# A change to a kernel

A Trainium2 kernel in raw Bass. Each change is traced through the code before it is run; then its result is given, and at the end why.

## The inputs

From the reference program:

~~~python
kernel_name = 'mk_vit_tower_d2_tok_img768_r4_58d432'
~~~

The reference program's inputs, by name, type and shape:

~~~text
x: float32 [64, 3, 224, 224]
L0_tok_W: float32 [192, 768]
L0_tok_b: float32 [192]
L0_attn_ln_w: float32 [192]
L0_attn_w_comp: float32 [192, 128]
L0_attn_w_qkv: float32 [128, 576]
L0_attn_w_reso: float32 [128, 48]
L0_attn_qn_w: float32 [16]
L0_attn_kn_w: float32 [16]
L0_attn_w_outgate: float32 [128, 192]
L0_attn_head_decay: float32 [12]
L0_attn_temperature: float32 [1]
L0_attn_w_proj: float32 [192, 192]
L0_attn_memn_w: float32 [192]
L0_attn_ffn_ln_w: float32 [192]
L0_attn_w1: float32 [192, 512]
L0_attn_w2: float32 [192, 512]
L0_attn_w3: float32 [512, 192]
L0_ffn_ln1_g: float32 [192]
L0_ffn_ln1_b: float32 [192]
L0_ffn_W1: float32 [768, 192]
L0_ffn_b1: float32 [768]
L0_ffn_ln2_g: float32 [768]
L0_ffn_ln2_b: float32 [768]
L0_ffn_W2: float32 [192, 768]
L0_ffn_b2: float32 [192]
L0_ffn_sparsity: float32 []
L1_attn_Wq: float32 [192, 192]
L1_attn_bq: float32 [192]
L1_attn_Wk: float32 [192, 192]
L1_attn_bk: float32 [192]
L1_attn_Wv: float32 [192, 192]
L1_attn_bv: float32 [192]
L1_attn_Wout: float32 [192, 192]
L1_attn_bout: float32 [192]
L1_ffn_w1: float32 [768, 192]
L1_ffn_b1: float32 [768]
L1_ffn_alpha_w1: float32 [768]
L1_ffn_alpha_a1: float32 [192]
L1_ffn_w2: float32 [192, 768]
L1_ffn_b2: float32 [192]
L1_ffn_alpha_w2: float32 [192]
L1_ffn_alpha_a2: float32 [768]
~~~

## The kernel

This version passes the check below. Parts that the changes do not touch are left out, as marked.

~~~python
from contextlib import ExitStack
import numpy as np
import concourse.bass as bass
from concourse import mybir
F32 = mybir.dt.float32
BF16 = mybir.dt.bfloat16
I32 = mybir.dt.int32
ALU = mybir.AluOpType
ACT = mybir.ActivationFunctionType
X = mybir.AxisListType.X
IMAGES, CHANNELS, SIDE, GRID = 64, 3, 224, 14
PATCH = SIDE // GRID
TOKENS = GRID * GRID
D = 192
KT = 2
KP = D // KT
PIX = CHANNELS * PATCH * PATCH
PIX_T = PIX // 128
H, DH = 12, 16
CH = TOKENS // 2
LAT = 128
GH = 512
GJ = GH // 128
HID = 768
HJ = HID // 128
HG = H // 4
EPS_LN, EPS_RMS = 1e-5, 1e-6
ROUND = 1.5 * 2.0 ** 23
QN, QP = -8.0, 7.0
N_W = D * HID
TILES = IMAGES * TOKENS // 128
GROUP, GROUP_C, GROUP_P = 448, 4, 112
GROUPS = IMAGES * TOKENS // GROUP
FC = 128
FLAT = 2 * FC
FLATS = IMAGES * TOKENS // FLAT
ROW = 4 * DH + 2 * H + 1
SEARCHED = 32
def reuse(eng, done, n, bufs=2):
    if isinstance(n, int) and n <= bufs:
        return
    eng.wait_ge(done, n - bufs)
def landed(n, buf, dmas=1):
    return (n + (1 - buf)) * (8 * dmas)
class Steps:
    def __init__(self, sem):
        self.sem, self.count = sem, 0
    def begin(self, eng):
        eng.sem_clear(self.sem)
        self.count = 0
    def mark(self, ins):
        self.count += 1
        ins.then_inc(self.sem, 1)
    def wait(self, eng):
        eng.wait_ge(self.sem, self.count)
    def link(self, eng, ins):
        self.mark(ins)
        self.wait(eng)
def pipeline(eng, items, stages, body):
    first = stages + 1
    end = items - (items - first) % 2
    def peeled(step):
        body(*[(step - k + 1, (step - k) % 2) if 0 <= step - k < items else None for k in range(stages)])
    for step in range(first):
        peeled(step)
    with eng.Fori(first, end - 1, 2) as it:
        for u in range(2):
            body(*[(eng.snap(it + (u - k + 1)), (first + u - k) % 2) for k in range(stages)])
    for step in range(end, items + stages - 1):
        peeled(step)
def pipeline_in_two(eng, items, stages, turn, body):
    first = stages + 1
    turn += (turn - first) % 2
    end = items - (items - first) % 2
    def peeled(step):
        body(*[(step - k + 1, (step - k) % 2) if 0 <= step - k < items else None for k in range(stages)],
             step < turn)
    for step in range(first):
        peeled(step)
    for lo, hi, early in ((first, turn, True), (turn, end, False)):
        with eng.Fori(lo, hi - 1, 2) as it:
            for u in range(2):
                body(*[(eng.snap(it + (u - k + 1)), (lo + u - k) % 2) for k in range(stages)], early)
    for step in range(end, items + stages - 1):
        peeled(step)
def unrolled(items, stages, body):
    for step in range(items + stages - 1):
        body(*[(step - k + 1, (step - k) % 2) if 0 <= step - k < items else None for k in range(stages)])
def of_parity(items, p):
    return (items + 1 - p) // 2
def image_runs(first, count, pieces):
    runs = []
    while count:
        image, at = first // TOKENS, first % TOKENS
        n = min(count, TOKENS - at)
        runs.append((image, at, n))
        first, count = first + n, count - n
    while len(runs) < pieces:
        i = max(range(len(runs)), key=lambda k: runs[k][2])
        image, at, n = runs[i]
        runs[i:i + 1] = [(image, at, n // 2), (image, at + n // 2, n - n // 2)]
    return runs
def build(nc, t, out, phases=4):
    ctx = ExitStack()
    def sem(name):
        return nc.alloc_semaphore(name)
    def psum(name):
        return ctx.enter_context(nc.psum_tensor(name, [128, 512], F32))
    with ctx:
        bank = [psum(f"bank{i}") for i in range(8)]
        scratch = [nc.dram_tensor(f"residual_{i}", (IMAGES, TOKENS, D), F32, kind="Internal").ap()
# ... lines 112 to 126 left out
COS = [1.0, -1 / 2, 1 / 24, -1 / 720, 1 / 40320, -1 / 3628800, 1 / 479001600, -1 / 87178291200]
PHASES = 4
class Quantile:
    def __init__(self, nc, ctx, sem):
        def sb(name, shape, dt=F32):
            return ctx.enter_context(nc.sbuf_tensor(name, shape, dt))
# ... lines 133 to 144 left out
def phase_a(nc, t, dst, bank, sem, stored, quant):
    with ExitStack() as ctx:
        def sb(name, shape, dt=F32):
            return ctx.enter_context(nc.sbuf_tensor("a_" + name, shape, dt))
        def s(name):
            return sem("a_" + name)
        C, N2 = 2, FLAT
        ident = sb("ident", [128, 128])
        w_tok = sb("w_tok", [128, PIX_T, D])
        b_tok = sb("b_tok", [FC, D])
        w_comp = sb("w_comp", [KP, KT, LAT])
        w_lat = sb("w_lat", [LAT, 3 * D + 4 * H + D])
        w_proj = sb("w_proj", [KP, KT, D])
        w_gu = sb("w_gu", [KP, KT, 2, GH])
        w_down = sb("w_down", [128, GJ, D])
        col = sb("col", [KP, 3, KT])
        rope_cs = sb("rope_cs", [CH, C, 2, DH])
        row = sb("row", [CH, C, ROW])
# ... lines 163 to 177 left out
        half_temp = sb("half_temp", [FC, 1])
        minus_one = sb("minus_one", [FC, 1])
        power = sb("power", [128, 2 * H])
        eps = sb("eps", [128, 4, 2 * H])
        pixels = sb("pixels", [128, 2, PIX_T, N2])
        h = sb("h", [FC, 2, C, D])
        stats = sb("stats", [FC, C, 6])
        mv = sb("mv", [FC, 2, C, 2])
        r_ln = sb("r_ln", [FC, 2, C])
        r_rms = sb("r_rms", [FC, 2, C])
        r_both = sb("r_both", [FC, 2, C])
        x0 = sb("x0", [FC, 2, C, D])
        xn = sb("xn", [FC, C, D])
        xn_t = sb("xn_t", [KP, KT, N2])
        lat_tanh = sb("lat_tanh", [LAT, N2])
        lat = sb("lat", [LAT, N2])
        qk_sq = sb("qk_sq", [FC, C, 2 * D])
        qk_ms = sb("qk_ms", [FC, C, 2 * H])
        qk_r = sb("qk_r", [FC, 2, C * 2 * H])
        qk_i = sb("qk_i", [FC, C * 2 * H], I32)
        qk_n = sb("qk_n", [FC, C, 2 * H, DH])
        qk_c = sb("qk_c", [FC, C, 2 * H, DH])
        qk_s = sb("qk_s", [FC, C, 2 * H, DH])
        qk_x = sb("qk_x", [FC, C, 2 * H, DH])
        qk_e = sb("qk_e", [FC, C, 2 * H, DH])
        qk_f = sb("qk_f", [FC, 2, C, 2 * H, 2 * DH])
        reso = sb("reso", [FC, C, H, 4])
        gate_tanh = sb("gate_tanh", [FC, C, D])
        out_gate = sb("out_gate", [FC, 2, C, D])
        v_raw = sb("v_raw", [FC, C, H, DH])
        gate = sb("gate", [FC, 10, C * H])
        v_f = sb("v_f", [FC, 2, C, H, 2 * DH])
        qk_t = sb("qk_t", [128, 2, C, 2, HG, FC])
        scores = sb("scores", [FC, C, H, FC])
        state = sb("state", [128, 2, C, H, 2 * DH])
        sums_t = sb("sums_t", [128, C, HG * FC])
        den = sb("den", [FC, 2, C * H])
        o = sb("o", [FC, C, D])
        junk = sb("junk", [FC, 4, D])
        o_ms = sb("o_ms", [FC, C])
        o_r = sb("o_r", [FC, C])
        o_t = sb("o_t", [KP, KT, N2])
        attn = sb("attn", [FC, C, D])
        x1 = sb("x1", [FC, C, D])
        h_x0 = sb("h_x0", [FC, 2, C, D])
        h_x1 = sb("h_x1", [FC, 2, C, D])
        x_ms = sb("x_ms", [FC, C])
        x_r = sb("x_r", [FC, C])
        xf = sb("xf", [FC, C, D])
        xf_t = sb("xf_t", [KP, KT, N2])
        up_tanh = sb("up_tanh", [128, GJ, N2])
        up_silu = sb("up_silu", [128, GJ, N2])
        gated = sb("gated", [128, GJ, N2])
        h_new = sb("h_new", [FC, 2, C, D])
        def two_chunks(b):
            return b[:, 0:2 * D].rearrange("p (c d) -> p c d", c=C)
        tok_p, wp_p, down_p = two_chunks(bank[0]), two_chunks(bank[0]), two_chunks(bank[6])
        sum_p = bank[0][:, 2 * D:2 * D + 2]
        lat_p = bank[1][:LAT, 0:N2]
        kv_p = bank[1][:, 0:C * HG * 4 * (DH + 1)].rearrange("p (c g x) -> p c g x", c=C, g=HG)
        sums_p = [bank[1][:, 0:HG * FC], bank[0][:, 0:HG * FC]]
        xt_p = bank[1][:KP, 0:KT * N2].rearrange("p (k n) -> p k n", k=KT)
        qkr_p, vg_p = [bank[2], bank[4]], [bank[3], bank[5]]
        qt_p, kt_p = [bank[2], bank[4]], [bank[3], bank[5]]
        gu_p = [bank[6], bank[7]]
        constants = s("constants_loaded")
        prepped = s("constants_prepared")
        pixels_in = [s(f"pixels_loaded_{i}") for i in range(2)]
        tok_done = s("tokens_embedded")
        h_ready = s("h_ready")
        mv_ready = s("ln_stats")
        ln_scaled = s("ln_scales")
        xn_ready = s("xn_ready")
        xt_done = s("xn_transposed")
        xt_copied = s("xn_t_ready")
        lat_done = s("latent_projected")
        lat_tanhed = s("latent_tanh")
        lat_ready = s("latent_ready")
        proj_done = s("latent_outputs")
        act_read = s("latent_outputs_read_by_act")
        sq_ready = s("qk_squares")
        scaled = s("qk_scales")
        qkn_ready = s("qk_normed")
        gate_ready = s("out_gate_ready")
        qkc_ready = s("qk_cos_part")
        qks_ready = s("qk_sin_part")
        rope_ready = s("qk_rotated")
        exp_ready = s("qk_exp")
        qkf_ready = s("qk_features")
        vf_ready = s("v_weighted")
        qkt_done = s("qk_transposed")
        qkt_copied = s("qk_t_ready")
        st_done = s("scores_done")
        st_masked = s("scores_masked")
        kv_done = s("state_summed")
        kv_masked = s("state_ready")
        sums_done = s("attention_sums_by_feature")
        sums_copied = s("attention_sums_in_sbuf")
# ... lines 276 to 278 left out
        or_ready = s("o_scales")
        ot_done = s("o_transposed")
        ot_copied = s("o_t_ready")
        wp_done = s("o_projected")
        attn_ready = s("attention_gated")
        x1_ready = s("x1_ready")
        hx0_ready = s("h_plus_x0")
        x1_squared = s("x1_square_sums")
        xr_ready = s("x1_scales")
        hx_ready = s("h_plus_x1")
        xf_ready = s("xf_ready")
        xft_done = s("xf_transposed")
        xft_copied = s("xf_t_ready")
        gu_done = s("gate_up_done")
        gu_tanhed = s("up_tanh")
        silu_ready = s("up_silu")
        gated_ready = s("gated_ready")
        down_done = s("down_done")
        hn_ready = s("h_new_ready")
        amp_ready = s("gate_amplitude")
        base_tanhed = s("base_gate_tanh")
        steps_p = Steps(s("steps_on_gpsimd"))
        steps_v = Steps(s("steps_on_vector"))
        prep_d = s("decay_on_vector")
        prep_p = s("prepare_on_gpsimd")
        prep_v = s("prepare_on_vector")
        prep_a = s("prepare_on_scalar")
        row_ready = s("position_rows_ready")
        row_stored = s("position_rows_stored")
# ... lines 308 to 312 left out
        row_table = nc.dram_tensor("a_position_rows", (2, TOKENS, ROW), F32, kind="Internal").ap()
        window = row_table.rearrange("r l x -> (r l) x")
        loads = [
            (ident[:], t["ident"]), (w_tok[:], t["w_tok"]), (b_tok[:], t["tok_b"].partition_broadcast(FC)),
            (w_comp[:], t["w_comp"]), (w_lat[:], t["w_lat"]), (w_proj[:], t["w_proj"]),
            (w_gu[:], t["w_gu"]), (w_down[:], t["w_down"]),
            (col[:, 0, :], t["ln_w"].rearrange("(k p) -> p k", p=KP)),
            (col[:, 1, :], t["memn_w"].rearrange("(k p) -> p k", p=KP)),
            (col[:, 2, :], t["ffn_ln_w"].rearrange("(k p) -> p k", p=KP)),
            (rope_cs[:], t["rope"]),
            (qk_w[:, 0, :], t["qn_w"].partition_broadcast(CH)),
# ... lines 324 to 368 left out
        def _(pe):
            def transpose4(to, of):
                for c in range(C):
                    for k in range(KT):
                        last = pe.transpose(to[:, k, c * FC:(c + 1) * FC], of[:, c, k * KP:(k + 1) * KP], ident[:])
                return last
            def gate_up(n, j):
                for part in range(2):
                    for k in range(KT):
                        last = pe.matmul(gu_p[j % 2][:, part * N2:(part + 1) * N2],
                                         w_gu[:, k, part, j * 128:(j + 1) * 128], xf_t[:, k, :],
                                         start=(k == 0), stop=(k == KT - 1))
                last.then_inc(gu_done, 1)
            def all_scores(n, p, c):
                for j in range(4):
                    if c:
                        pe.wait_ge(st_masked, (n - 1) * 8 + j + 1)
                    for g in range(HG):
                        r = slice(32 * j, 32 * j + DH)
                        last = pe.matmul(bank[4 + j][:, g * FC:(g + 1) * FC],
                                         qk_t[r, p, c, 1, g, :], qk_t[r, p, c, 0, g, :], start=True, stop=True)
                    last.then_inc(st_done, 1)
            def project(c):
                pe.matmul(qkr_p[c][:, 0:432], lat[:, c * FC:(c + 1) * FC], w_lat[:, 0:432], start=True, stop=True)
                pe.matmul(vg_p[c][:, 0:384], lat[:, c * FC:(c + 1) * FC], w_lat[:, 432:816],
                          start=True, stop=True).then_inc(proj_done, 1)
            def attend(n, p, c):
                for g in range(HG):
                    for j in range(4):
                        pe.matmul(sums_p[c][32 * j:32 * j + 32, g * FC:(g + 1) * FC], v_f[:, p, c, 4 * g + j, :],
                                  scores[:, c, j * HG + g, :], start=(g == 0), stop=False, skip_group_check=True)
                for g in range(HG):
                    last = pe.matmul(sums_p[c][:, g * FC:(g + 1) * FC],
                                     state[:, p, c, 4 * g:4 * g + 4, :].rearrange("p a b -> p (a b)"),
                                     qk_t[:, p, c, 0, g, :], start=False, stop=True, skip_group_check=True)
                last.then_inc(sums_done, 1)
            def by_token(n, c):
                pe.wait_ge(sums_copied, (n - 1) * 2 + c + 1)
                for g in range(HG):
                    last = pe.transpose(sums_p[c][:, g * FC:(g + 1) * FC], sums_t[:, c, g * FC:(g + 1) * FC], ident[:])
                return last
            def body(s0, s1, s2, s3, early):
                if s0:
                    n, p = s0
                    pe.wait_ge(pixels_in[p], landed(n, p, 3))
                    reuse(pe, h_ready, n, 1)
                    reuse(pe, attn_ready, n, 3)
                    if not early:
                        pe.wait_ge(quant.kept, SEARCHED)
# ... lines 418 to 426 left out
                if s1:
                    n, p = s1
                    pe.wait_ge(xt_copied, n)
                    for k in range(KT):
                        last = pe.matmul(lat_p, w_comp[:, k, :], xn_t[:, k, :], start=(k == 0), stop=(k == KT - 1))
                    last.then_inc(lat_done, 1)
                if s2:
# ... lines 434 to 436 left out
                if s1:
                    pe.wait_ge(lat_ready, s1[0])
                    project(0)
                if s2:
# ... lines 441 to 477 left out
                if s3:
                    n, p = s3
                    pe.wait_ge(gated_ready, (n - 1) * GJ + 1)
                    gate_up(n, 2)
                if s2:
# ... lines 483 to 485 left out
                if s3:
                    n, p = s3
                    pe.wait_ge(gated_ready, (n - 1) * GJ + 2)
                    gate_up(n, 3)
                if s2:
                    n, p = s2
                    pe.wait_ge(ot_copied, n)
                    if s0:
                        pe.wait_ge(h_ready, s0[0])
                    for c in range(C):
                        for k in range(KT):
                            last = pe.matmul(wp_p[:, c, :], o_t[:, k, c * FC:(c + 1) * FC], w_proj[:, k, :],
                                             start=(k == 0), stop=(k == KT - 1))
                    last.then_inc(wp_done, 1)
                if s0:
                    n, p = s0
                    pe.wait_ge(xn_ready, n * 2)
                    transpose4(xt_p, xn).then_inc(xt_done, 1)
                if s1:
                    n, p = s1
                    pe.wait_ge(act_read, n * 2)
                    pe.wait_ge(gate_ready, n * 2)
                    for c in range(C):
                        pe.wait_ge(inner_ready, (n - 1) * 2 + c + 1)
                        for part, to in enumerate((qt_p[c], kt_p[c])):
                            for g in range(HG):
                                last = pe.transpose(to[:, g * FC:(g + 1) * FC],
                                                    qk_f[:, p, c, part * H + 4 * g:part * H + 4 * g + 4, :]
                                                    .rearrange("p a b -> p (a b)"), ident[:])
                            last.then_inc(qkt_done, 1)
                if s3 and early:
                    pe.wait_ge(quant.counted, s3[0])
                    if s2:
                        pe.wait_ge(attn_ready, s2[0])
                    pe.matmul(sum_p, quant.ones[:], quant.counts[:], start=True, stop=True).then_inc(quant.summed, 1)
                if s3:
                    n, p = s3
                    pe.wait_ge(gated_ready, n * GJ)
                    for c in range(C):
                        for j in range(GJ):
                            last = pe.matmul(down_p[:, c, :], gated[:, j, c * FC:(c + 1) * FC], w_down[:, j, :],
                                             start=(j == 0), stop=(j == GJ - 1))
                    last.then_inc(down_done, 1)
                if s2:
# ... lines 530 to 532 left out
                        pe.wait_ge(xt_copied, s0[0])
                    transpose4(xt_p, xf).then_inc(xft_done, 1)
            pe.wait_ge(prepped, 2)
            pipeline_in_two(pe, FLATS, 4, SEARCHED + 3, body)
        @block.scalar
        def _(act):
            act.wait_ge(constants, 16 * len(loads))
            nc.scalar.activation(decay[:, 1, :], decay[:, 0, :], ACT.Exp, scale=-1.0).then_inc(prep_a, 1)
            act.wait_ge(prep_v, 1)
            nc.scalar.activation(decay[:, 0, :], decay[:, 1, :], ACT.Ln).then_inc(prep_a, 1)
            act.wait_ge(prep_a, 2)
            for c in range(C):
                nc.scalar.activation(df[:, c, :], decay[:, 0, :], ACT.Exp, scale=position[:, c:c + 1])\
                    .then_inc(prep_a, 1)
            nc.scalar.mul(w_lat[:], w_lat[:], 0.5).then_inc(prep_a, 1)
            nc.scalar.mul(w_down[:], w_down[:], 0.5).then_inc(prep_a, 1)
            act.wait_ge(prep_a, 6)
            nc.scalar.mul(half_temp[:], half_temp[:], 0.5).then_inc(prepped, 1)
            def tanh_up(n, j):
                act.wait_ge(gu_done, (n - 1) * GJ + j + 1)
                nc.scalar.activation(up_tanh[:, j, :], gu_p[j % 2][:, 0:N2], ACT.Tanh, scale=0.5)\
                    .then_inc(gu_tanhed, 1)
            def copy_sums(n, c):
                act.wait_ge(sums_done, (n - 1) * 2 + c + 1)
                nc.scalar.copy(sums_t[:, c, :], sums_p[c]).then_inc(sums_copied, 1)
            def body(s0, s1, s2, s3):
                if s1:
                    n, p = s1
                    act.wait_ge(lat_done, n)
                    nc.scalar.activation(lat_tanh[:], lat_p, ACT.Tanh, scale=0.5).then_inc(lat_tanhed, 1)
                    reuse(act, vf_ready, n, 1)
                    for c in range(C):
                        act.wait_ge(proj_done, (n - 1) * 2 + c + 1)
                        nc.scalar.activation(qk_sq[:, c, :], qkr_p[c][:, 0:384], ACT.Square).then_inc(sq_ready, 1)
                        nc.scalar.activation(gate_tanh[:, c, :], vg_p[c][:, D:2 * D], ACT.Tanh, scale=0.5)
                        nc.scalar.activation(reso[:, c].rearrange("p h f -> p (h f)"), qkr_p[c][:, 384:432],
                                             ACT.Tanh, scale=0.5)
                        nc.scalar.copy(v_raw[:, c].rearrange("p h e -> p (h e)"), vg_p[c][:, 0:D])\
                            .then_inc(act_read, 1)
                if s2:
                    copy_sums(s2[0], 0)
                if s3:
                    tanh_up(s3[0], 0)
                if s2:
                    copy_sums(s2[0], 1)
                if s3:
                    tanh_up(s3[0], 1)
                if s2:
                    n, p = s2
                    act.wait_ge(o_ready, n)
                    for c in range(C):
                        last = nc.scalar.activation(junk[:, c], o[:, c, :], ACT.Square, accum_out=o_ms[:, c:c + 1])
                    last.then_inc(o_squared, 1)
                if s2:
                    act.wait_ge(ot_done, s2[0])
                    nc.scalar.copy(o_t[:], xt_p).then_inc(ot_copied, 1)
                if s3:
                    tanh_up(s3[0], 2)
                if s1:
                    n, p = s1
                    for c in range(C):
                        act.wait_ge(rope_ready, (n - 1) * 2 + c + 1)
                        nc.scalar.activation(qk_e[:, c], qk_x[:, c], ACT.Exp, bias=minus_one[:, 0:1]).then_inc(exp_ready, 1)
                if s3:
                    tanh_up(s3[0], 3)
                if s1:
                    n, p = s1
                    act.wait_ge(marked, n)
                    for c in range(C):
                        act.wait_ge(qkf_ready, (n - 1) * 2 + c + 1)
                        for part in range(2):
                            f = qk_f[:, p, c, part * H:part * H + H, :]
                            last = nc.scalar.activation(f[:, :, DH:2 * DH], f[:, :, 0:DH], ACT.Copy,
                                                        scale=marks[:, p, part, c:c + 1])
                        last.then_inc(inner_ready, 1)
                if s2:
                    n, p = s2
                    act.wait_ge(x1_ready, n)
                    for c in range(C):
# ... lines 612 to 617 left out
                if s2:
                    n, p = s2
                    act.wait_ge(xr_ready, n)
                    for c in range(C):
                        last = nc.scalar.activation(xf[:, c, :], x1[:, c, :], ACT.Copy, scale=x_r[:, c:c + 1])
                    last.then_inc(xf_ready, 1)
                if s1:
# ... lines 625 to 631 left out
                    act.wait_ge(amp_ready, n)
                    nc.scalar.activation(gate[:, 8, :], gate[:, 7, :], ACT.Tanh, scale=half_temp[:, 0:1])\
                        .then_inc(base_tanhed, 1)
                if s2:
# ... lines 636 to 639 left out
        def _(pool):
            ts, tt = nc.gpsimd.tensor_scalar, nc.gpsimd.tensor_tensor
            def body(s0, s1, s2, s3):
# ... lines 643 to 663 left out
                G = [gate[:, i, :] for i in range(10)]
                if s1:
                    n, p = s1
                    pool.wait_ge(act_read, n * 2)
                    link(tt(G[1], f[:, :, 1], f[:, :, 3], ALU.subtract))
                    link(ts(G[0], f[:, :, 0], 0.5, 0.5, ALU.mult, ALU.add))
# ... lines 670 to 676 left out
                def cos_part(n, p, c):
                    pool.wait_ge(qkn_ready, (n - 1) * 2 + c + 1)
                    for part in range(2):
                        hs = slice(part * H, part * H + H)
                        last = tt(qk_c[:, c, hs, :], qk_n[:, c, hs, :],
                                  rows_in[:, p, c, part * DH:(part + 1) * DH].unsqueeze(1)
                                  .broadcast_to([FC, H, DH]), ALU.mult)
                    last.then_inc(qkc_ready, 1)
# ... lines 685 to 734 left out
        def _(dve):
            ts, tt, stt = nc.vector.tensor_scalar, nc.vector.tensor_tensor, nc.vector.scalar_tensor_tensor
            done = [0]
            def prep(ins):
                done[0] += 1
                ins.then_inc(prep_v, 1)
                dve.wait_ge(prep_v, done[0])
            dve.wait_ge(constants, 16 * len(loads))
            dve.wait_ge(prep_a, 1)
            exp_v = decay[:, 1, :]
            nc.vector.tensor_scalar(exp_v, exp_v, 1.0, None, ALU.add).then_inc(prep_d, 1)
# ... lines 746 to 751 left out
            prep(ts(decay[:, 2, :], exp_v, -1.0, 1.0, ALU.mult, ALU.add))
            dve.wait_ge(prep_a, 4)
            cos = [row[:, :, part * DH:(part + 1) * DH] for part in range(2)]
            sin = [row[:, :, (2 + part) * DH:(3 + part) * DH] for part in range(2)]
# ... lines 756 to 764 left out
                def w(lo, hi):
                    return qk_w[:, part, lo:hi].unsqueeze(1).broadcast_to([CH, C, hi - lo])
                prep(tt(cos[part], rope_cs[:, :, 0, :], w(0, 16), ALU.mult))
                prep(tt(sin[part][:, :, 0:8], rope_cs[:, :, 1, 0:8], w(8, 16), ALU.mult))
                prep(tt(sin[part][:, :, 8:16], rope_cs[:, :, 1, 8:16], w(0, 8), ALU.mult))
            ts(row[:, :, 0:4 * DH], row[:, :, 0:4 * DH], 4.0, None, ALU.mult).then_inc(row_ready, 1)
            dve.wait_ge(prep_p, 13)
            prep(ts(causal[:], line[:, 0:FC], lane[:, 0:1], None, ALU.is_ge))
            for j in range(4):
                r = slice(32 * j, 32 * j + 32)
                prep(ts(diag[r].rearrange("p a b -> p (a b)"), diag[r].rearrange("p a b -> p (a b)"),
                        lane[r, 0:1], float(32 * j + DH) - 0.5, ALU.mult, ALU.is_gt))
            prep(nc.vector.memset(quant.found[:], 0))
            for k in range(KT):
                prep(ts(w_comp[:, k, :], w_comp[:, k, :], col[:, 0, k:k + 1], None, ALU.mult))
                prep(ts(w_proj[:, k, :], w_proj[:, k, :], col[:, 1, k:k + 1], 0.5 * D ** 0.5, ALU.mult, ALU.mult))
                prep(ts(w_gu[:, k].rearrange("p a b -> p (a b)"), w_gu[:, k].rearrange("p a b -> p (a b)"),
                        col[:, 2, k:k + 1], D ** 0.5, ALU.mult, ALU.mult))
            rank = quant.rank
            prep(ts(rank[:, 0:1], rank[:, 0:1], float(N_W - 1), None, ALU.mult))
            prep(ts(rank[:, 1:2], rank[:, 0:1], 2.0 ** 23, -2.0 ** 23, ALU.add, ALU.add))
            prep(tt(rank[:, 2:3], rank[:, 1:2], rank[:, 0:1], ALU.is_gt))
            prep(tt(rank[:, 1:2], rank[:, 1:2], rank[:, 2:3], ALU.subtract))
            prep(tt(rank[:, 2:3], rank[:, 0:1], rank[:, 1:2], ALU.subtract))
            prep(stt(quant.absw[:], quant.absw[:], -1.0, quant.absw[:], ALU.mult, ALU.max))
            prep(nc.vector.memset(quant.bit[:], 1 << 30))
            nc.vector.memset(quant.keep[:], 0).then_inc(prepped, 1)
            def square_sums(n, c):
                dve.wait_ge(sq_ready, (n - 1) * 2 + c + 1)
                last = nc.vector.tensor_reduce(qk_ms[:, c, :], qk_sq[:, c, :].rearrange("p (n e) -> p n e", e=DH),
                                               X, ALU.add)
                return last
            def gated_ffn(n, j):
                dve.wait_ge(gu_tanhed, (n - 1) * GJ + j + 1)
                stt(up_silu[:, j, :], up_tanh[:, j, :], 1.0, gu_p[j % 2][:, 0:N2], ALU.add, ALU.mult)\
                    .then_inc(silu_ready, 1)
                dve.wait_ge(silu_ready, (n - 1) * GJ + j + 1)
                tt(gated[:, j, :], up_silu[:, j, :], gu_p[j % 2][:, N2:2 * N2], ALU.mult)\
                    .then_inc(gated_ready, 1)
            def norm_x(n, p, c):
                dve.wait_ge(ln_scaled, n)
                ts(xn[:, c, :], h[:, p, c, :], mv[:, p, c, 0:1], r_both[:, p, c:c + 1],
                   ALU.subtract, ALU.mult).then_inc(xn_ready, 1)
            def body(s0, s1, s2, s3, early):
                link = lambda ins: steps_v.link(dve, ins)
                steps_v.begin(dve)
                if s3 and early:
                    reuse(dve, quant.kept, s3[0], 1)
                    link(tt(quant.trial[:], quant.found[:], quant.bit[:], ALU.bitwise_or))
                    for m in range(2):
                        last = ts(quant.below[:, m, :], quant.absw[:, m, :], quant.trial[:, m:m + 1].bitcast(F32), None,
                                  ALU.is_lt, ALU.add, accum_out=quant.counts[:, m:m + 1])
                    last.then_inc(quant.counted, 1)
                if s0:
                    n, p = s0
                    dve.wait_ge(tok_done, n)
                    reuse(dve, hx0_ready, n)
                    tt(h[:, p], tok_p, b_tok[:].unsqueeze(1).broadcast_to([FC, C, D]), ALU.add).then_inc(h_ready, 1)
                if s1:
                    n, p = s1
                    dve.wait_ge(lat_tanhed, n)
                    stt(lat[:], lat_tanh[:], 1.0, lat_p, ALU.add, ALU.mult).then_inc(lat_ready, 1)
                if s0:
                    n, p = s0
                    dve.wait_ge(h_ready, n)
                    for c in range(C):
                        last = nc.vector.bn_stats(stats[:, c, :], h[:, p, c, :])
                    link(last)
                    for c in range(C):
                        last = nc.vector.bn_aggr(mv[:, p, c, :], stats[:, c, :])
                    last.then_inc(mv_ready, 1)
                if s2:
                    n, p = s2
                    dve.wait_ge(mask_ready, n * 2)
                    for c in range(C):
                        for j in range(4):
# ... lines 841 to 851 left out
                    added = [kv[:, c].rearrange("p g (a b) -> p (g a) b", b=DH + 1) for c in range(C)]
                    link(stt(held[1], held[0], marks[:, p, 2, 0:1], added[0], ALU.mult, ALU.add))
                    stt(held[2], held[1], marks[:, p, 2, 1:2], added[1], ALU.mult, ALU.add).then_inc(state_ready, 1)
                if s1:
                    n, p = s1
                    dve.wait_ge(rows_loaded[p], landed(n, p, 4))
                    for c in range(C):
                        stt(mask[:, p, c, :], at_query[:, p, c, :], rows_in[:, p, c, ROW - 1:ROW], causal[:],
                            ALU.is_ge, ALU.mult).then_inc(mask_ready, 1)
                    reuse(dve, inner_ready, n * 2, 4)
# ... lines 862 to 870 left out
                    link(ts(ms, ms, DH * EPS_RMS, None, ALU.add))
                    steps_v.mark(ts(qk_i[:], ms.bitcast(I32), 1, None, ALU.logical_shift_right))
                if s0:
                    norm_x(*s0, 0)
                if s1:
                    steps_v.wait(dve)
                    steps_v.mark(ts(r.bitcast(I32), qk_i[:], -1, 0x5f3759df, ALU.mult, ALU.add))
                if s0:
                    norm_x(*s0, 1)
                if s1:
                    steps_v.wait(dve)
                    for step in range(3):
                        link(tt(half, ms, r, ALU.mult))
                        steps_v.mark(stt(half, half, -0.5, r, ALU.mult, ALU.mult))
                        if step < C:
                            dve.wait_ge(act_read, (n - 1) * 2 + step + 1)
                            stt(out_gate[:, p, step, :], gate_tanh[:, step, :], 1.0, vg_p[step][:, D:2 * D],
                                ALU.add, ALU.mult).then_inc(gate_ready, 1)
                        steps_v.wait(dve)
                        link(stt(r, half, 1.5, r, ALU.add, ALU.mult))
                    for c in range(C):
                        tt(qk_n[:, c], qkr_p[c][:, 0:2 * D].rearrange("p (n e) -> p n e", e=DH),
                           r[:, c * 2 * H:(c + 1) * 2 * H].unsqueeze(2).broadcast_to([FC, 2 * H, DH]),
                           ALU.mult).then_inc(qkn_ready, 1)
                if s3:
                    gated_ffn(s3[0], 0)
                if s1:
                    for c in range(C):
                        dve.wait_ge(qkn_ready, (n - 1) * 2 + c + 1)
                        qn = qk_n[:, c].rearrange("p (t h) e -> p t h e", t=2)
                        qs = qk_s[:, c].rearrange("p (t h) e -> p t h e", t=2)
                        for a, b in ((0, 8), (8, 0)):
                            sin = rows_in[:, p, c, 2 * DH:4 * DH].rearrange("p (t e) -> p t e", t=2)[:, :, a:a + 8]
                            last = tt(qs[:, :, :, a:a + 8], qn[:, :, :, b:b + 8],
                                      sin.unsqueeze(2).broadcast_to([FC, 2, H, 8]), ALU.mult)
                        last.then_inc(qks_ready, 1)
# ... lines 907 to 921 left out
                if s1:
                    n, p = s1
                    for c in range(C):
                        dve.wait_ge(qks_ready, (n - 1) * 2 + c + 1)
                        dve.wait_ge(qkc_ready, (n - 1) * 2 + c + 1)
                        stt(qk_x[:, c], qk_c[:, c], 1.0, qk_s[:, c], ALU.add, ALU.add).then_inc(rope_ready, 1)
                if s3:
                    gated_ffn(s3[0], 2)
                if s1:
                    n, p = s1
                    for c in range(C):
                        dve.wait_ge(exp_ready, (n - 1) * 2 + c + 1)
                        stt(qk_f[:, p, c, :, 0:DH], qk_e[:, c], 1.0, qk_x[:, c], ALU.min, ALU.max).then_inc(qkf_ready, 1)
                if s3:
                    gated_ffn(s3[0], 3)
                if s2:
                    n, p = s2
                    dve.wait_ge(wp_done, n)
                    dve.wait_ge(or_ready, n)
                    reuse(dve, hx_ready, n, 1)
                    for c in range(C):
                        last = stt(attn[:, c, :], wp_p[:, c, :], o_r[:, c:c + 1], out_gate[:, p, c, :],
                                   ALU.mult, ALU.mult)
                    last.then_inc(attn_ready, 1)
                    dve.wait_ge(attn_ready, n)
                    dve.wait_ge(hx0_ready, n)
                    tt(x1[:], x0[:, p], attn[:], ALU.add).then_inc(x1_ready, 1)
                if s3 and early:
                    dve.wait_ge(quant.summed, s3[0])
                    link(ts(quant.keep[:], sum_p, quant.rank[:, 1:2], None, ALU.is_le))
                    link(tt(quant.keep[:], quant.keep[:], quant.bit[:], ALU.mult))
                    tt(quant.found[:], quant.found[:], quant.keep[:], ALU.bitwise_or).then_inc(quant.kept, 1)
                    link(ts(quant.bit[:], quant.bit[:], 1, None, ALU.logical_shift_right))
                if s3:
# ... lines 956 to 962 left out
def phase_b(nc, t, src, dst, bank, sem, arrived, stored, quant):
    with ExitStack() as ctx:
        def sb(name, shape, dt=F32):
            return ctx.enter_context(nc.sbuf_tensor("b_" + name, shape, dt))
        def s(name):
            return sem("b_" + name)
        HALF = HID // 2
# ... lines 970 to 985 left out
        th = sb("thresholds", [128, 8])
        scale = sb("scale", [128, 2])
        h_in = sb("h_in", [128, 2, D])
        stats = sb("stats", [128, 6])
# ... lines 990 to 1056 left out
            def body(s0, s1, s2, s3, s4):
                if s0:
                    n, p = s0
                    reuse(sp, y_ready, n)
                    reuse(sp, hb_ready, n)
                    sp.dma_start(h_in[:, p], src_t[n - 1]).then_inc(h_loaded[p], 16)
                if s4:
                    n, p = s4
                    sp.wait_ge(hn_ready, n)
                    sp.dma_start(dst_t[n - 1], h_new[:, p]).then_inc(stored[p], 16)
# ... lines 1067 to 1082 left out
            def up(n, p, half):
                if not (isinstance(n, int) and n == 1):
                    pe.wait_ge(z_ready, (n - 1) * 2)
                for k in range(KT):
                    last = pe.matmul(up_p[half], y_t[:, p, k, :], w1[:, k, half * HALF:(half + 1) * HALF],
                                     start=(k == 0), stop=(k == KT - 1))
                last.then_inc(up_done, 1)
# ... lines 1090 to 1121 left out
            def gelus(n, p, half):
                act.wait_ge(z_ready, (n - 1) * 2 + half + 1)
                hs = slice(half * HALF, (half + 1) * HALF)
                nc.scalar.activation(gelu[:, p, hs], z[:, hs], ACT.Gelu_apprx_tanh).then_inc(gelu_ready, 1)
# ... lines 1126 to 1180 left out
        def _(dve):
            ts, tt, stt = nc.vector.tensor_scalar, nc.vector.tensor_tensor, nc.vector.scalar_tensor_tensor
            prep_v.begin(dve)
            def prep(ins):
                prep_v.link(dve, ins)
# ... lines 1186 to 1199 left out
            prep(ts(th[:, 0:2], bank[0][:, 0:2], th[:, 7:8], None, ALU.is_le))
            prep(ts(scale[:], bank[0][:, 2:4], 1.0 / N_W, None, ALU.mult))
            prep(ts(least[:, 2:4], least[:, 2:4], -1.0, None, ALU.mult))
            prep(tt(th[:, 2:4], th[:, 0:2], least[:, 2:4], ALU.mult))
# ... lines 1204 to 1207 left out
            prep(ts(th[:, 2:4], th[:, 2:4], rank[:, 2:3], None, ALU.mult))
            prep(stt(th[:, 2:4], found, th[:, 6:7], th[:, 2:4], ALU.mult, ALU.add))
            prep(ts(th[:, 4:6], th[:, 2:4], -1.0, None, ALU.mult))
            dve.wait_ge(constants, 16 * len(loads))
            for w, low, m, P in ((w1, w1_low, 0, KP), (w2, w2_low, 1, 128)):
                prep(ts(low[:], w[:], th[:P, 4 + m:5 + m], None, ALU.is_lt))
                prep(stt(w[:].rearrange("p a b -> p (a b)"), w[:].rearrange("p a b -> p (a b)"), th[:P, 2 + m:3 + m],
                         low[:].rearrange("p a b -> p (a b)"), ALU.is_gt, ALU.subtract))
                prep(ts(w[:], w[:], scale[:P, m:m + 1], None, ALU.mult))
            for k in range(KT):
                prep(ts(beta1[:, k, :], quant.ones[:KP, :], gb1[:, 1, k:k + 1], None, ALU.mult))
# ... lines 1219 to 1231 left out
            def bias(n, half):
                hs = slice(half * HALF, (half + 1) * HALF)
                dve.wait_ge(up_done, (n - 1) * 2 + half + 1)
                tt(z[:, hs], up_p[half], b1[:, hs], ALU.add).then_inc(z_ready, 1)
# ... lines 1236 to 1274 left out
def phase_c(nc, t, src, dst, bank, sem, arrived, stored):
    with ExitStack() as ctx:
        def sb(name, shape, dt=F32):
            return ctx.enter_context(nc.sbuf_tensor("c_" + name, shape, dt))
        def s(name):
            return sem("c_" + name)
        S = IMAGES
        B = 2
        PAIRS = H // 2
# ... lines 1284 to 1357 left out
        def rows_of(dram, n, b):
            return dram.rearrange("i (t b) d -> t b i d", b=B)[n - 1, b]
# ... lines 1360 to 1390 left out
            def project_v(n, p, o):
                for b in range(B):
                    for k in range(KT):
                        last = pe.matmul(v_p[64 * o:64 * o + 64, b * 96:(b + 1) * 96],
                                         y_t[:, p, k, 64 * b:64 * b + 64], w_v[:, k, o, :],
                                         start=(k == 0), stop=(k == KT - 1))
                return last
            def project_qk(n, p, w, to, done):
                for g in range(HG):
                    for k in range(KT):
                        last = pe.matmul(to[:, g * 128:(g + 1) * 128], w[:, k, g, :], y_t[:, p, k, :],
                                         start=(k == 0), stop=(k == KT - 1))
                last.then_inc(done, 1)
# ... lines 1404 to 1476 left out
        def _(act):
            def body(s0, s1, s2, s3, s4):
# ... lines 1479 to 1482 left out
                if s1:
# ... lines 1484 to 1487 left out
                    for g in range(HG):
                        last = nc.scalar.activation(q_t[:, p, g, :], q_p[:, g * 128:(g + 1) * 128], ACT.Identity,
                                                    bias=b_qk[:, 0, g:g + 1], scale=DH ** -0.5)
                    last.then_inc(q_ready, 1)
                if s2:
# ... lines 1493 to 1521 left out
            def body(s0, s1, s2, s3, s4):
                if s0:
                    n, p = s0
                    steps_p.begin(pool)
                    pool.wait_ge(mv_ready, n)
                    steps_p.link(pool, tt(r[:, p:p + 1], mv[:, p, 1:2], eps[:], ALU.add))
                    tt(r[:, p:p + 1], r[:, p:p + 1], power[:], ALU.pow).then_inc(r_ready, 1)
                if s4:
                    n, p = s4
                    pool.wait_ge(res_loaded[p], landed(n, p, B))
                    reuse(pool, hn_ready, n, 1)
                    tt(h_b[:], h_res[:, p], b_out[:], ALU.add).then_inc(hb_ready, 1)
# ... lines 1534 to 1600 left out
def phase_d(nc, t, src, dst, bank, sem, arrived, stored):
    with ExitStack() as ctx:
        def sb(name, shape, dt=F32):
            return ctx.enter_context(nc.sbuf_tensor("d_" + name, shape, dt))
        def s(name):
            return sem("d_" + name)
        C, P = GROUP_C, GROUP_P
# ... lines 1608 to 1737 left out
        def _(act):
            act.wait_ge(prepped, 1)
            def body(s0, s1, s2, s3):
                if s2:
# ... lines 1742 to 1744 left out
                    for j in range(HJ):
                        act.wait_ge(up_done, (n - 1) * HJ + j + 1)
                        nc.scalar.activation(g[:, p, j, :], bank[1 + j % 4][:, 0:GROUP], ACT.Gelu,
                                             bias=cols[:, 1, j:j + 1], scale=cols[:, 0, j:j + 1]).then_inc(gelu_ready, 1)
                        if j % 3 == 2:
                            G = g[:, p, j - 2:j + 1, :]
                            act.wait_ge(gelu_ready, (n - 1) * HJ + j + 1)
                            nc.scalar.activation(G, G, ACT.Identity, bias=levels[:, 2:3], scale=means[:, 3:4])\
                                .then_inc(scaled, 1)
                if s1:
# ... lines 1755 to 1789 left out
        def _(dve):
            ts, tt = nc.vector.tensor_scalar, nc.vector.tensor_tensor
            prep_v.begin(dve)
            def prep(ins):
                prep_v.link(dve, ins)
# ... lines 1795 to 1818 left out
            def clip(n, p, half):
                G = g[:, p, 3 * half:3 * half + 3, :]
                dve.wait_ge(scaled, (n - 1) * 2 + half + 1)
                ts(G, G, levels[:, 0:1], levels[:, 1:2], ALU.min, ALU.max).then_inc(clipped, 1)
# ... lines 1823 to 1875 left out
def rows(w, p):
    w = np.asarray(w)
    return np.ascontiguousarray(w.reshape(-1, p, w.shape[1]).transpose(1, 0, 2))
def padded_heads(w):
    w = w.reshape(HG, 4, DH, -1)
    w = np.concatenate([w, np.zeros_like(w)], 2).reshape(HG, 128, -1)
    if w.shape[2] == 1:
        return w.transpose(2, 1, 0)
    return w.transpose(2, 0, 1).reshape(KT, KP, HG, 128).transpose(1, 0, 2, 3)
def kernel(**inputs):
# ... lines 1886 to 1892 left out
    arrays = {
        "pixels": pixels,
        "w_tok": rows(a["L0_tok_W"].T, 128), "tok_b": a["L0_tok_b"],
        "w_comp": rows(a[at + "w_comp"], KP),
        "w_lat": np.concatenate([a[at + "w_qkv"][:, :2 * D], a[at + "w_reso"], a[at + "w_qkv"][:, 2 * D:],
                                 a[at + "w_outgate"]], 1),
        "w_proj": rows(a[at + "w_proj"], KP),
        "w_gu": np.stack([rows(a[at + "w1"], KP), rows(a[at + "w2"], KP)], 2),
        "w_down": rows(a[at + "w3"], 128),
        "ln_w": a[at + "ln_w"], "qn_w": a[at + "qn_w"], "kn_w": a[at + "kn_w"],
        "head_decay": a[at + "head_decay"], "temperature": a[at + "temperature"],
# ... lines 1904 to 1923 left out
    t = {k: nc.dram_tensor(k, v.shape, mybir.dt.from_np(v.dtype), kind="ExternalInput").ap()
         for k, v in arrays.items()}
    out = nc.dram_tensor("out", (IMAGES, TOKENS, D), F32, kind="ExternalOutput").ap()
# ... lines 1927 to 1930 left out
~~~

## The check

Each version is built for the chip and then run in the instruction-level simulator with its race detector on. The run must end, and the outputs must be finite and agree with the reference within bounds. A version can fail by a data race, a semaphore race, a deadlock, NaN or inf, wrong values, a read of memory that it has not written, or a refusal by the build. The simulator fills memory that was never written with NaN and refuses most reads of bytes that still belong to an earlier tile.

## Change 1, to the kernel above

~~~diff
--- before.py
+++ after.py
@@ -189,7 +189,6 @@
         x0 = sb("x0", [FC, 2, C, D])
         xn = sb("xn", [FC, C, D])
         xn_t = sb("xn_t", [KP, KT, N2])
-        lat_tanh = sb("lat_tanh", [LAT, N2])
         lat = sb("lat", [LAT, N2])
         qk_sq = sb("qk_sq", [FC, C, 2 * D])
         qk_ms = sb("qk_ms", [FC, C, 2 * H])
@@ -202,7 +201,6 @@
         qk_e = sb("qk_e", [FC, C, 2 * H, DH])
         qk_f = sb("qk_f", [FC, 2, C, 2 * H, 2 * DH])
         reso = sb("reso", [FC, C, H, 4])
-        gate_tanh = sb("gate_tanh", [FC, C, D])
         out_gate = sb("out_gate", [FC, 2, C, D])
         v_raw = sb("v_raw", [FC, C, H, DH])
         gate = sb("gate", [FC, 10, C * H])
@@ -225,7 +223,6 @@
         x_r = sb("x_r", [FC, C])
         xf = sb("xf", [FC, C, D])
         xf_t = sb("xf_t", [KP, KT, N2])
-        up_tanh = sb("up_tanh", [128, GJ, N2])
         up_silu = sb("up_silu", [128, GJ, N2])
         gated = sb("gated", [128, GJ, N2])
         h_new = sb("h_new", [FC, 2, C, D])
@@ -251,14 +248,12 @@
         xt_done = s("xn_transposed")
         xt_copied = s("xn_t_ready")
         lat_done = s("latent_projected")
-        lat_tanhed = s("latent_tanh")
         lat_ready = s("latent_ready")
         proj_done = s("latent_outputs")
         act_read = s("latent_outputs_read_by_act")
         sq_ready = s("qk_squares")
         scaled = s("qk_scales")
         qkn_ready = s("qk_normed")
-        gate_ready = s("out_gate_ready")
         qkc_ready = s("qk_cos_part")
         qks_ready = s("qk_sin_part")
         rope_ready = s("qk_rotated")
@@ -290,7 +285,6 @@
         xft_done = s("xf_transposed")
         xft_copied = s("xf_t_ready")
         gu_done = s("gate_up_done")
-        gu_tanhed = s("up_tanh")
         silu_ready = s("up_silu")
         gated_ready = s("gated_ready")
         down_done = s("down_done")
@@ -504,7 +498,6 @@
                 if s1:
                     n, p = s1
                     pe.wait_ge(act_read, n * 2)
-                    pe.wait_ge(gate_ready, n * 2)
                     for c in range(C):
                         pe.wait_ge(inner_ready, (n - 1) * 2 + c + 1)
                         for part, to in enumerate((qt_p[c], kt_p[c])):
@@ -544,14 +537,11 @@
             for c in range(C):
                 nc.scalar.activation(df[:, c, :], decay[:, 0, :], ACT.Exp, scale=position[:, c:c + 1])\
                     .then_inc(prep_a, 1)
-            nc.scalar.mul(w_lat[:], w_lat[:], 0.5).then_inc(prep_a, 1)
-            nc.scalar.mul(w_down[:], w_down[:], 0.5).then_inc(prep_a, 1)
-            act.wait_ge(prep_a, 6)
             nc.scalar.mul(half_temp[:], half_temp[:], 0.5).then_inc(prepped, 1)
-            def tanh_up(n, j):
+            def silu_up(n, j):
                 act.wait_ge(gu_done, (n - 1) * GJ + j + 1)
-                nc.scalar.activation(up_tanh[:, j, :], gu_p[j % 2][:, 0:N2], ACT.Tanh, scale=0.5)\
-                    .then_inc(gu_tanhed, 1)
+                reuse(act, gated_ready, (n - 1) * GJ + j + 1, GJ)
+                nc.scalar.activation(up_silu[:, j, :], gu_p[j % 2][:, 0:N2], ACT.Silu).then_inc(silu_ready, 1)
             def copy_sums(n, c):
                 act.wait_ge(sums_done, (n - 1) * 2 + c + 1)
                 nc.scalar.copy(sums_t[:, c, :], sums_p[c]).then_inc(sums_copied, 1)
@@ -559,12 +549,14 @@
                 if s1:
                     n, p = s1
                     act.wait_ge(lat_done, n)
-                    nc.scalar.activation(lat_tanh[:], lat_p, ACT.Tanh, scale=0.5).then_inc(lat_tanhed, 1)
+                    nc.scalar.activation(lat[:], lat_p, ACT.Silu).then_inc(lat_ready, 1)
                     reuse(act, vf_ready, n, 1)
                     for c in range(C):
                         act.wait_ge(proj_done, (n - 1) * 2 + c + 1)
                         nc.scalar.activation(qk_sq[:, c, :], qkr_p[c][:, 0:384], ACT.Square).then_inc(sq_ready, 1)
-                        nc.scalar.activation(gate_tanh[:, c, :], vg_p[c][:, D:2 * D], ACT.Tanh, scale=0.5)
+                        if c == 0:
+                            reuse(act, attn_ready, n)
+                        nc.scalar.activation(out_gate[:, p, c, :], vg_p[c][:, D:2 * D], ACT.Silu)
                         nc.scalar.activation(reso[:, c].rearrange("p h f -> p (h f)"), qkr_p[c][:, 384:432],
                                              ACT.Tanh, scale=0.5)
                         nc.scalar.copy(v_raw[:, c].rearrange("p h e -> p (h e)"), vg_p[c][:, 0:D])\
@@ -572,11 +564,11 @@
                 if s2:
                     copy_sums(s2[0], 0)
                 if s3:
-                    tanh_up(s3[0], 0)
+                    silu_up(s3[0], 0)
                 if s2:
                     copy_sums(s2[0], 1)
                 if s3:
-                    tanh_up(s3[0], 1)
+                    silu_up(s3[0], 1)
                 if s2:
                     n, p = s2
                     act.wait_ge(o_ready, n)
@@ -587,14 +579,14 @@
                     act.wait_ge(ot_done, s2[0])
                     nc.scalar.copy(o_t[:], xt_p).then_inc(ot_copied, 1)
                 if s3:
-                    tanh_up(s3[0], 2)
+                    silu_up(s3[0], 2)
                 if s1:
                     n, p = s1
                     for c in range(C):
                         act.wait_ge(rope_ready, (n - 1) * 2 + c + 1)
                         nc.scalar.activation(qk_e[:, c], qk_x[:, c], ACT.Exp, bias=minus_one[:, 0:1]).then_inc(exp_ready, 1)
                 if s3:
-                    tanh_up(s3[0], 3)
+                    silu_up(s3[0], 3)
                 if s1:
                     n, p = s1
                     act.wait_ge(marked, n)
@@ -777,7 +769,7 @@
             prep(nc.vector.memset(quant.found[:], 0))
             for k in range(KT):
                 prep(ts(w_comp[:, k, :], w_comp[:, k, :], col[:, 0, k:k + 1], None, ALU.mult))
-                prep(ts(w_proj[:, k, :], w_proj[:, k, :], col[:, 1, k:k + 1], 0.5 * D ** 0.5, ALU.mult, ALU.mult))
+                prep(ts(w_proj[:, k, :], w_proj[:, k, :], col[:, 1, k:k + 1], D ** 0.5, ALU.mult, ALU.mult))
                 prep(ts(w_gu[:, k].rearrange("p a b -> p (a b)"), w_gu[:, k].rearrange("p a b -> p (a b)"),
                         col[:, 2, k:k + 1], D ** 0.5, ALU.mult, ALU.mult))
             rank = quant.rank
@@ -795,9 +787,6 @@
                                                X, ALU.add)
                 return last
             def gated_ffn(n, j):
-                dve.wait_ge(gu_tanhed, (n - 1) * GJ + j + 1)
-                stt(up_silu[:, j, :], up_tanh[:, j, :], 1.0, gu_p[j % 2][:, 0:N2], ALU.add, ALU.mult)\
-                    .then_inc(silu_ready, 1)
                 dve.wait_ge(silu_ready, (n - 1) * GJ + j + 1)
                 tt(gated[:, j, :], up_silu[:, j, :], gu_p[j % 2][:, N2:2 * N2], ALU.mult)\
                     .then_inc(gated_ready, 1)
@@ -820,10 +809,6 @@
                     dve.wait_ge(tok_done, n)
                     reuse(dve, hx0_ready, n)
                     tt(h[:, p], tok_p, b_tok[:].unsqueeze(1).broadcast_to([FC, C, D]), ALU.add).then_inc(h_ready, 1)
-                if s1:
-                    n, p = s1
-                    dve.wait_ge(lat_tanhed, n)
-                    stt(lat[:], lat_tanh[:], 1.0, lat_p, ALU.add, ALU.mult).then_inc(lat_ready, 1)
                 if s0:
                     n, p = s0
                     dve.wait_ge(h_ready, n)
@@ -882,10 +867,6 @@
                     for step in range(3):
                         link(tt(half, ms, r, ALU.mult))
                         steps_v.mark(stt(half, half, -0.5, r, ALU.mult, ALU.mult))
-                        if step < C:
-                            dve.wait_ge(act_read, (n - 1) * 2 + step + 1)
-                            stt(out_gate[:, p, step, :], gate_tanh[:, step, :], 1.0, vg_p[step][:, D:2 * D],
-                                ALU.add, ALU.mult).then_inc(gate_ready, 1)
                         steps_v.wait(dve)
                         link(stt(r, half, 1.5, r, ALU.add, ALU.mult))
                     for c in range(C):
@@ -938,6 +919,7 @@
                     n, p = s2
                     dve.wait_ge(wp_done, n)
                     dve.wait_ge(or_ready, n)
+                    dve.wait_ge(act_read, n * 2)
                     reuse(dve, hx_ready, n, 1)
                     for c in range(C):
                         last = stt(attn[:, c, :], wp_p[:, c, :], o_r[:, c:c + 1], out_gate[:, p, c, :],
~~~

### Trace

1. The hunks in order.
 - SBUF tensors `lat_tanh`, `gate_tanh` and `up_tanh` go.
 - Semaphores `lat_tanhed`, `gate_ready` and `gu_tanhed` go.
 - PE loses `pe.wait_ge(gate_ready, n * 2)` before the transposes into `qt_p`/`kt_p` (banks 2 to 5).
 - ACT preparation loses the halving of `w_lat` and `w_down`, and the wait for `prep_a` 6.
 - `tanh_up` becomes `silu_up`: Silu from `gu_p[j % 2]` (banks 6/7) into `up_silu`, with a `gated_ready` guard.
 - ACT writes `lat` and `out_gate[:, p, c, :]` by Silu, the latter behind `reuse(act, attn_ready, n)`.
 - The `w_proj` factor changes from `0.5 * D ** 0.5` to `D ** 0.5`.
 - DVE loses its writes of `up_silu`, `lat` and `out_gate`, with the waits on `gu_tanhed`, `lat_tanhed` and `act_read`.
 - DVE gains `dve.wait_ge(act_read, n * 2)` before `attn`.

2. Arithmetic. Formerly `lat = (tanh(x/2)+1)*x`, which is 2·silu(x), and `w_lat` was halved. Now it is silu(x) with the full `w_lat`, so the product is equal. `out_gate` drops a factor 2 and `w_proj` loses its 0.5. `up_silu` drops a factor 2 and `w_down` is no longer halved. All three pairs balance. The resonance, value and gate columns of `w_lat` also read `lat`, and their product is unchanged too.

3. Preparation counts. `prep_a` now gets 1 (Exp), 1 (Ln) and 2 (`df`), total 4. The printed consumers ask for 1, 2 and 4. `prepped` still gets one from `half_temp` and one from `quant.keep`, matching `pe.wait_ge(prepped, 2)`. Is `w_lat` still loaded before PE uses it? ACT waits for all `constants` before it can reach the `prepped` increment, so yes. Lines 746 to 764 are partly left out; no printed line asks for 5 or 6.

4. `lat`. ACT waits `lat_done` n and then overwrites it. The previous readers are `project(0)` and `project(1)` of item n-1. PE issues them before the latent matmul of n, and the Trainium skill's TensorE page states that matmuls complete in program order. `lat_done` therefore covers the overwrite. PE reads `lat` after `pe.wait_ge(lat_ready, s1[0])`, with one increment per item: 1 at n=1, 25 at n=25, 49 at n=49. The only reader of `lat_p` is now the Silu that raises `lat_ready`, so later writes to bank 1 keep their guard.

5. `up_silu`. Item 1, j=0..3 gives arguments 1..4, all ints within GJ=4, so no wait is emitted. Item 2, j=0 has argument 5 and waits `gated_ready >= 1`, the read of slot 0 by item 1. Item 25, j=2 waits 99-4=95, item 24's slot 2. Item 49, j=3 waits 196-4=192. Each is the exact previous reader of that slot. DVE reads after `silu_ready` (n-1)*4+j+1, now incremented once per j by ACT alone. PE's refill for j=2 waits `gated_ready` (n-1)*4+1, which follows both ACT's and DVE's reads of the bank.

6. Can these guards cycle? `silu_up(n, 0)` needs the previous step's `gated_ffn`, fed by `silu_ready` already issued by ACT in that step. DVE's other waits there concern the previous step, so no cycle forms.

7. `out_gate`. For n=1,2 `reuse` returns. For n=3, slot p=0, ACT waits `attn_ready >= 1`, the read of item 1's slot 0. For n=25 it waits 23, for n=49 it waits 47. At step t, s1 carries n=t and item t-2 was s2 in the previous step. ACT already waited that item's `x1_ready`, which follows `attn_ready`, so the new wait is met on arrival. One guard at c=0 covers both chunks, because the increment is on the last `attn` instruction.

8. Reader of `out_gate`. DVE waits `act_read` n*2. The writing Silu has no increment of its own, but `v_raw`'s copy follows it on ACT and raises `act_read`. The PSUM page states that the ScalarE queue is strict FIFO and that engine-attached updates fire on completion, so count 2n follows both chunks' writes. Item 1 asks 2, item 25 asks 50, item 49 asks 98.

9. Removed PE wait. `gate_ready` held banks 3 and 5 until DVE had read the gate half. DVE no longer reads the gate half. ACT's reads precede `act_read` n*2, which PE still waits on. DVE's `qk_n` reads of banks 2 and 4 lead to `rope_ready`, `exp_ready`, `qkf_ready` and `inner_ready`, which PE also waits on.

10. What else did the removed DVE waits on `act_read` order? DVE's `qk_n` for c=1 reads `qkr_p[1]`, bank 4. ACT's `reso` Tanh reads columns 384:432 of the same bank after `sq_ready` for c=1. Before, DVE waited `act_read` for c=1 first. Now the printed lines leave only `sq_ready` (n-1)*2+2, which precedes that Tanh. For c=0 the second `sq_ready` comes after the first `reso` read, so bank 2 is ordered.

11. Weight of step 10. Both accesses are reads, so no bytes change on either side. The Trainium skill's PSUM page, however, says that ScalarE reads against VectorE reads of one bank and quadrant collide on the chip. DVE reaches `qk_n` only after the reduction, the shift, both `norm_x` calls and three linked refinement rounds, while ACT has a 192-column Silu and a 48-column Tanh left. Lines 862 to 870 are left out and may hold another wait. Whether the check flags two unordered reads is not shown, so this stays an open risk, not a certain failure.

12. The lost `lat_tanhed` wait also tied DVE to ACT's start of the step. Between there and the `sq_ready` waits, the printed DVE work writes `stats`, `mv`, state and mask data. ACT's printed reads of `x1`, `o` and `qk_x` involve writes that come after `sq_ready`, which gives the same order. `qk_e` is rewritten by ACT only after `rope_ready` of the new item, behind DVE's old read.

13. Operand legality. Silu is listed among the ScalarE functions. Inputs are fp32 PSUM and outputs fp32 SBUF, with equal shapes [128,256] and [128,192]. SBUF use shrinks.

14. Forecast. Values balance, the reuse counts match and no wait closes a cycle. The riskiest new access by bytes is ACT's write of `out_gate`, closed by `reuse(act, attn_ready, n)` and `dve.wait_ge(act_read, n * 2)`. The remaining doubt is the read-read overlap in bank 4, which would show as a bank conflict. A pass is more likely.

Verdict before the run: it passes the check (chance of passing: 64 in 100).

### Result

The version failed with a data race.

~~~text
PsumBankConflict: PSUM bank conflict (core 0): DVE READ(bank4) and the earlier Activation READ(bank4) both use PSUM bank 4, partitions 0-31, and nothing orders them: the earlier instruction is Activation instruction #14 and engine DVE is only synchronized with Activation instructions through #12.
Prior Instruction I-2401 : ACT Activation out=[dt.float32@a_reso_set+48:[[96, 128], [1, 48]]] in=[dt.float32@bank4_set+384:[[512, 128], [1, 48]], 0, 0.5, 0] func=ActivationFunctionType.Tanh 
Current Instruction I-3743 : DVE TensorTensor out=[dt.float32@a_qk_n_set+384:[[768, 128], [1, 384]]] in=[dt.float32@bank4_set:[[512, 128], [1, 384]], dt.float32@a_qk_r_set+24:[[96, 128], [1, 24], [0, 16]]] op=AluOpType.mult  update:S[a_qk_normed]++1
~~~

## Trying a fix

Step 10 found this fault: DVE I-3743 is the c=1 `qk_n` product reading bank 4, and ACT I-2401 is instruction #14, the `reso` Tanh on columns 384:432. DVE is synchronized only through #12. The repair must restore an `act_read` wait before each `qk_n` read.

~~~diff
--- before.py
+++ after.py
@@ -871,4 +871,5 @@
                         link(stt(r, half, 1.5, r, ALU.add, ALU.mult))
                     for c in range(C):
+                        dve.wait_ge(act_read, (n - 1) * 2 + c + 1)
                         tt(qk_n[:, c], qkr_p[c][:, 0:2 * D].rearrange("p (n e) -> p n e", e=DH),
                            r[:, c * 2 * H:(c + 1) * 2 * H].unsqueeze(2).broadcast_to([FC, 2 * H, DH]),
~~~

The `v_raw` copy raises `act_read` after the `reso` Tanh in ACT order, so count (n-1)*2+c+1 orders both banks before DVE reads them. The printed ACT waits ahead of that increment need no DVE work after `qk_n` in the same step, so no cycle should form, and no space is added. The remaining risk is a hidden fault in left-out lines, where the removed `lat_ready` path through DVE carried an order. A pass is likelier. Chance of passing: 82 in 100.

The patched version passed the check.

The run confirms that the wait closes the race in the simulator and that nothing else fails there; the patched version was not run on a chip. It cures the fault. "before each `qk_n` read" asks for too much: for c=0 the second `sq_ready` already follows the bank 2 Tanh, so that wait adds no order. For c=1 the product has to follow the Tanh, and so the gate Silu ahead of it in ACT's queue. The `v_raw` copy reads bank 5, so waiting for it is more order than bank 4 needs, but its `act_read` is the first printed increment after the Tanh.

## Why change 1 failed

In the kernel before the change, the refinement loop held `dve.wait_ge(act_read, (n - 1) * 2 + step + 1)` for steps 0 and 1, which put DVE behind ACT's reads of both chunks. Change 1 deleted it with the `out_gate` `stt`.

The Trainium skill's PSUM page gives the deciding rule: two engines on one bank and quadrant collide, reads against reads included. On a chip an overlap in time would raise `PSUM_COLLISION` and mostly return wrong data to the readers.

The trace in hindsight. Step 10 found the fault. The error is in steps 11 and 14. Step 11 was right that the check's text does not say whether two unordered reads are flagged, but it then set DVE's refinement rounds against ACT's remaining work, as if elapsed time were order. Its "no bytes change on either side" holds for the bank's contents, but not for what colliding readers receive. The PSUM page it cited includes reads against reads and asks for a semaphore guard by bank and quadrant. No wait in the printed loop, `link(tt(half, ms, r, ALU.mult))` through `link(stt(r, half, 1.5, r, ALU.add, ALU.mult))`, names an ACT semaphore. Lines 862 to 870 are left out, so the printed code alone could not close the question; the run shows that nothing there ordered the pair, and the durations did not enter into it.

Step 9 is right about PE but considered only the PE side of banks 2 to 5. Step 5's counts and step 7's `attn_ready` thresholds stand on recount, and the patched version passes with those lines as they are.

To carry over. When a change deletes a block that holds a wait, list what that wait ordered for later instructions on the same engine, and treat any two engines' accesses to one PSUM bank and quadrant, reads against reads included, as needing an order carried by semaphores, however far apart they seem in time.
